# A change to a kernel

A Trainium2 kernel in raw Bass. Each change is traced through the code before it is run; then its result is given, and at the end why.

## The inputs

From the reference program:

~~~python
kernel_name = 'mk_metaformer_d1_conv_nchw256_r2_97c587'
~~~

The reference program's inputs, by name, type and shape:

~~~text
x: float32 [8, 128, 32, 32]
L0_conv_wq: float32 [256, 128, 1, 1]
L0_conv_wk: float32 [256, 128, 3, 3]
L0_conv_wv: float32 [256, 128, 3, 3]
L0_conv_mix: float32 [8, 8]
L0_conv_wo: float32 [256, 256, 1, 1]
L0_conv_bo: float32 [256]
L0_ffn_Wr: float32 [128, 8]
L0_ffn_br: float32 [8]
L0_ffn_ln_g: float32 [8, 128]
L0_ffn_ln_b: float32 [8, 128]
L0_ffn_W1: float32 [8, 128, 512]
L0_ffn_b1: float32 [8, 512]
L0_ffn_W2: float32 [8, 512, 128]
L0_ffn_b2: float32 [8, 128]
~~~

## The kernel

This version passes the check below. Parts that the changes do not touch are left out, as marked.

~~~python
import numpy as np
import concourse.bass as bass
from concourse import mybir
from contextlib import ExitStack
B, C, IMG = 8, 128, 32
TOK = IMG * IMG
HEADS, DH = 8, 32
INNER = HEADS * DH
TAPS = 9
HALFW = IMG // 2
WINO = (1, 2, 0, 3)
EXP, HID = 8, 512
SCALE = DH ** -0.5
P = 128
NB = 512
QC = 4
QT = TOK // QC
KC = TOK // P
UNITS = HEADS * QC
MROW = 3 * DH
VW = INNER + 2
HK = HID // P
NTOK = B * TOK
ROW = C + 2
WROW = (2 * HID + HK, 2 * HID + 1)
NT = 2 * NTOK // NB + EXP - 1
NFULL = 2 * (B - 1) * TOK // NB - EXP + 1
NREST = NT - NFULL
NROWS = EXP * NTOK + 8 * NB
FILL = KC * P
MW = (KC + 1) * EXP
NRK = 53
XR = 6
YR = 5
# ... lines 35 to 41 stand in the diff
    if isinstance(count, int) and count <= 0:
        return
    eng.wait_ge(sem, count)
def build(nc, x, wq, wk, wv, mix, wo, bo, wr, br, ln_g, ln_b, w1, b1, w2, b2,
          pos2, rot_cos, rot_sin, rank, out):
    f32, f32r, i32, ui32 = mybir.dt.float32, mybir.dt.float32r, mybir.dt.int32, mybir.dt.uint32
    ALU, ACT, AX = mybir.AluOpType, mybir.ActivationFunctionType, mybir.AxisListType.X
    x_d = x.rearrange("b c h w -> b c (h w)")
    out_d = out.rearrange("b c h w -> b c (h w)")
    mid_d = nc.dram_tensor("mid", (B, C, TOK), f32, kind="Internal").ap()
    rows_d = nc.dram_tensor("rows", (NROWS, ROW), f32, kind="Internal").ap()
    stk_d = nc.dram_tensor("stk", (4, 2, P, TOK), f32, kind="Internal").ap()
    yrows_d = nc.dram_tensor("yrows", (2 * NTOK, C), f32, kind="Internal").ap()
    wall_d = [nc.dram_tensor(f"wall{i}", (EXP, P, WROW[i]), f32, kind="Internal").ap() for i in range(2)]
    def f(ap):
        return ap.bitcast(f32)
    def bc(ap, shape):
        return ap.to_broadcast(shape)
    ctx = ExitStack()
    with ctx:
        attn = ExitStack()
        def sem(name):
            return ctx.enter_context(nc.semaphore(name))
        def keep(name, shape, dt):
            return ctx.enter_context(nc.sbuf_tensor(name, shape, dt))
        def a_sb(name, shape, dt):
            return attn.enter_context(nc.sbuf_tensor(name, shape, dt))
        def under(name, shape):
            with ExitStack() as early:
                return early.enter_context(nc.sbuf_tensor(name, shape, f32))
        PV = [ctx.enter_context(nc.psum_tensor(f"PV{i}", [P, NB], f32)) for i in range(2)]
        ST = [ctx.enter_context(nc.psum_tensor(f"ST{i}", [P, 2 * NB], f32)) for i in range(2)]
        MX = ctx.enter_context(nc.psum_tensor("MX", [P, 2 * NB], f32))
        def conv_bank(g):
            return ST[g % 4 // 2][:, g % 2 * NB:(g % 2 + 1) * NB]
        ident = keep("ident", [P, P], f32)
        mean_w = keep("mean_w", [P, P], f32)
        mean_c = keep("mean_c", [P, 2], f32)
        ones_row = keep("ones_row", [1, P], f32)
        vec_row = keep("vec_row", [EXP, 3, C], f32)
        b1_row = keep("b1_row", [EXP * HK, P], f32)
        wr_sb = keep("wr_sb", [C, EXP], f32)
        wr_c = keep("wr_c", [C, EXP], f32)
        br_row = keep("br_row", [1, EXP], f32)
# ... lines 86 to 107 left out
        run = keep("run", [P, EXP], f32)
# ... lines 109 to 113 left out
        xt = xr[1][:, :, :].rearrange("p a b -> p (a b)")[:, 0:TOK]
        wch = a_sb("wch", [P, 2, 3, 4, INNER], f32r)
        wcl = a_sb("wcl", [P, 2, 3, 4, INNER], f32r)
        kst = [a_sb(f"kst{i}", [MROW + 1, TOK], f32r) for i in range(2)]
        qst = [a_sb(f"qst{i}", [MROW + 1, TOK], f32r) for i in range(2)]
# ... lines 119 to 121 left out
        lnb = under("lnb", [P, 2, TOK])
        ln_s, ln_x = lnb[:, 0, :], lnb[:, 1, :]
        xh = a_sb("xh", [P, TOK], f32r)
        xl = a_sb("xl", [P, TOK], f32r)
        wqh = a_sb("wqh", [P, INNER], f32r)
        wql = a_sb("wql", [P, INNER], f32r)
        cos_sb = a_sb("cos_sb", [P, TOK], f32)
        sin_sb = a_sb("sin_sb", [P, TOK], f32)
        pos_sb = a_sb("pos_sb", [P, TOK], f32)
# ... lines 131 to 138 left out
        woh = a_sb("woh", [P, 2, 2 * C], f32r)
        wol = a_sb("wol", [P, 2, 2 * C], f32r)
        acc = a_sb("acc", [P, KC, INNER], f32)
        xg = a_sb("xg", [P, TOK], f32)
# ... lines 143 to 145 left out
        eg = tmp[:, :, :].rearrange("p a b -> p (a b)")
        rs = a_sb("rs", [P, 3, KC], f32)
        rl = a_sb("rl", [P, 2], f32)
        mix_sb = a_sb("mix_sb", [P, HEADS * HEADS], f32)
        bo_sb = a_sb("bo_sb", [P, 2], f32)
        hbo = a_sb("hbo", [P, 1], f32)
        RAWC = C * TAPS
        raw_c = [[raw1[:, 0:RAWC], raw1[:, RAWC:2 * RAWC]], [raw1[:, 2 * RAWC:3 * RAWC], raw2[:, 0:RAWC]]]
        raw_q = [raw2[:, RAWC + oc * C:RAWC + (oc + 1) * C] for oc in range(2)]
        raw_o = [raw2[:, RAWC + 2 * C + oc * INNER:RAWC + 2 * C + (oc + 1) * INNER] for oc in range(2)]
        outer = [raw2[:, 2 * RAWC + i * 3 * P:2 * RAWC + (i + 1) * 3 * P].rearrange("p (y c) -> p y c", y=3) for i in range(4)]
        middle = [E32[:, i // 2, i % 2 * 3 * P:(i % 2 + 1) * 3 * P].rearrange("p (y c) -> p y c", y=3) for i in range(4)]
        mixed = [(acc if i < 2 else raw3)[:, :, :].rearrange("p a b -> p (a b)")[:, i % 2 * 6 * P:(i % 2 + 1) * 6 * P]
                 .rearrange("p (s y c) -> p s y c", s=2, y=3) for i in range(4)]
        u32 = rt[:, :, :, :].rearrange("p a b c -> p (a b) c")
        rot_a = [E32[:, i, 0:NB] for i in range(2)]
        rot_s = [E32[:, i, NB:2 * NB] for i in range(2)]
        vt = [a_sb(f"vt{i}", [P, NB], f32) for i in range(2)]
        mix_row = vt[1][0:1, 0:HEADS * HEADS]
        oh = Eh[:, 1, 0:4, :].rearrange("p a b -> p (a b)").rearrange("p (c t) -> p c t", c=2)
        ol = El[:, 1, 0:4, :].rearrange("p a b -> p (a b)").rearrange("p (c t) -> p c t", c=2)
        oh2 = Eh[:, 0, 0:4, :].rearrange("p a b -> p (a b)").rearrange("p (c t) -> p c t", c=2)
        ol2 = El[:, 0, 0:4, :].rearrange("p a b -> p (a b)").rearrange("p (c t) -> p c t", c=2)
        attn_end = attn.pop_all()
        attn_end.close()
        cnt, tiles, cum, drop, cap = (keep(n, [P, EXP], f32) for n in ("cnt", "tiles", "cum", "drop", "cap"))
        used = keep("used", [P, EXP + 1], f32)
        jb = keep("jb", [P, NREST], f32)
        cmp = keep("cmp", [P, EXP, 2 * EXP], f32)
        cml = keep("cml", [P, EXP, EXP], f32)
        ge = keep("ge", [P, NFULL, EXP], f32)
        gd = keep("gd", [P, NFULL, EXP], f32)
        e_f = keep("e_f", [P, NFULL], f32)
        r_f = keep("r_f", [P, NFULL], f32)
        e_list = keep("e_list", [P, NT], i32)
        r_list = keep("r_list", [P, NT], i32)
        wt = [[keep(f"wt{i}{par}", [P, WROW[i]], f32r) for par in range(2)] for i in range(2)]
        xrow = [keep(f"xrow{i}", [P, 4, ROW], f32) for i in range(XR)]
        idx = [keep(f"idx{i}", [P, 4], ui32) for i in range(XR)]
        xnh = [keep(f"xnh{i}", [P, NB], f32r) for i in range(2)]
        xnl = [keep(f"xnl{i}", [P, NB], f32r) for i in range(2)]
        h32 = keep("h32", [P, 2, HK, NB], f32)
        hh = keep("hh", [P, 2, HK, NB], f32r)
# ... lines 189 to 196 stand in the diff
        Y, YT = PV[0][:, :], PV[1][:, :]
        XT = [MX[:, i * NB:(i + 1) * NB] for i in range(2)]
        TX, CB = XT
        s_const = sem("s_const")
        s_ones = sem("s_ones")
        s_negid = sem("s_negid")
        s_wload = sem("s_wload")
        s_tload = sem("s_tload")
        s_wT = sem("s_wT")
        s_wThi = sem("s_wThi")
        s_wTlo = sem("s_wTlo")
        s_mixp = sem("s_mixp")
        s_mix = sem("s_mix")
        s_xt = sem("s_xt")
        s_mean = sem("s_mean")
        s_cent = sem("s_cent")
        s_sq = sem("s_sq")
        s_var = sem("s_var")
        s_rsq = sem("s_rsq")
        s_rstd = sem("s_rstd")
        s_rbc = sem("s_rbc")
        s_xn = sem("s_xn")
        s_xhi = sem("s_xhi")
        s_xin = sem("s_xin")
        s_wa, s_wb, s_wtr = sem("s_wa"), sem("s_wb"), sem("s_wtr")
        s_u = sem("s_u")
        s_uhi = sem("s_uhi")
        s_uin = sem("s_uin")
        s_mc = sem("s_mc")
        s_ms = sem("s_ms")
        s_eo = sem("s_eo")
        s_sd = [sem(f"s_sd{i}") for i in range(2)]
        s_cv = sem("s_cv")
        s_rot = sem("s_rot")
        s_rf = sem("s_rf")
        s_rr = sem("s_rr")
        s_rhi = sem("s_rhi")
        s_rlo = sem("s_rlo")
        s_stk = [sem(f"s_stk{i}") for i in range(2)]
        s_vhi = sem("s_vhi")
        s_vlo = sem("s_vlo")
        s_mx = sem("s_mx")
        s_red = sem("s_red")
# ... lines 240 to 260 left out
        s_rx = sem("s_rx")
        s_rt = sem("s_rt")
        s_xr = sem("s_xr")
        s_lg = sem("s_lg")
        s_rk = sem("s_rk")
        s_fac = sem("s_fac")
        s_nx = sem("s_nx")
        s_rd = sem("s_rd")
        s_re = sem("s_re")
        s_mk = sem("s_mk")
        s_px = sem("s_px")
        s_pr = sem("s_pr")
        s_slot = sem("s_slot")
        s_xc = sem("s_xc")
        s_sc = [sem(f"s_sc{i}") for i in range(2)]
        t_vec = sem("t_vec")
        t_col = sem("t_col")
        t_colv = sem("t_colv")
        t_lnb = sem("t_lnb")
        t_raw = sem("t_raw")
        t_b1 = sem("t_b1")
        t_wst = sem("t_wst")
        t_wo = sem("t_wo")
        t_rx = sem("t_rx")
        t_xr = sem("t_xr")
        t_whi = sem("t_whi")
        t_wlo = sem("t_wlo")
        t_cst = sem("t_cst")
        t_lk = sem("t_lk")
        t_list = sem("t_list")
        t_x = [sem(f"t_x{i}") for i in range(XR)]
        t_w = [[sem(f"t_w{i}{par}") for par in range(2)] for i in range(2)]
        t_xt = sem("t_xt")
        t_xnh, t_xnl = sem("t_xnh"), sem("t_xnl")
        t_h = sem("t_h")
        t_gl = sem("t_gl")
        t_hh = sem("t_hh")
        t_hh1 = sem("t_hh1")
        t_hl = sem("t_hl")
        t_y = sem("t_y")
        t_ye = sem("t_ye")
        t_yt = sem("t_yt")
        t_yw = sem("t_yw")
# ... lines 304 to 313 stand in the diff
        def last_split(hf):
            return (oh2, ol2) if hf == 1 else (oh, ol)
        def table(t, g):
            if g < 4:
                return t[:, g % 2 * NB:(g % 2 + 1) * NB]
            return t[:, :].rearrange("p (t two) -> p two t", two=2)[:, g % 2, :]
        block = ctx.enter_context(nc.Block())
        @block.sync
        def _(sp):
            sp.dma_start(xt, x_d[0, :, :]).then_inc(s_xt, 16)
            for w, d in enumerate((wk, wv)):
                for oc in range(2):
                    sp.dma_start(raw_c[w][oc], d.rearrange("o c y x -> o (c y x)")[oc * P:(oc + 1) * P, :]).then_inc(s_wload, 16)
            for oc in range(2):
                sp.dma_start(raw_q[oc], wq.rearrange("o c y x -> o (c y x)")[oc * P:(oc + 1) * P, :]).then_inc(s_wload, 16)
                sp.dma_start(raw_o[oc], wo.rearrange("o c y x -> o (c y x)")[oc * P:(oc + 1) * P, :]).then_inc(s_wload, 16)
            sp.dma_start(pos_sb[:, :], pos2).then_inc(s_tload, 16)
            sp.dma_start(cos_sb[:, :], rot_cos).then_inc(s_tload, 16)
            sp.dma_start(sin_sb[:, :], rot_sin).then_inc(s_tload, 16)
            sp.dma_start(mix_row[:, :], mix.rearrange("h g -> (h g)").rearrange("(a n) -> a n", a=1)).then_inc(s_tload, 16)
            sp.dma_start(bo_sb[:, :], bo.rearrange("(a p) -> p a", p=P), allow_slow_non_contiguous=True).then_inc(s_tload, 16)
            sp.dma_start(vec_row[:, 0, :], ln_g).then_inc(t_vec, 16)
            sp.dma_start(vec_row[:, 1, :], ln_b).then_inc(t_vec, 16)
            sp.dma_start(b1_row[:, :], b1.rearrange("e (k p) -> (e k) p", p=P)).then_inc(t_vec, 16)
            sp.dma_start(vec_row[:, 2, :], b2).then_inc(t_vec, 16)
            sp.dma_start(wr_sb[:, :], wr).then_inc(t_vec, 16)
            sp.dma_start(br_row[:, :], br.rearrange("(a n) -> a n", a=1)).then_inc(t_vec, 16)
            sp.dma_start(rank_row[:, :], rank).then_inc(t_vec, 16)
            def stacks(b, h):
                par, c, r = h % 2, h // 4, h % 4 * DH
                if h > 0:
                    wait(sp, s_st, b * 64 + 8 * h - 8)
                for row, part in enumerate((2, 3, 2)):
                    sp.dma_start(f(kst[par][row * DH:(row + 1) * DH, :]), stk_d[part, c, r:r + DH, :]).then_inc(s_stk[par], 16)
                for row, part in enumerate((0, 0, 1)):
                    sp.dma_start(f(qst[par][row * DH:(row + 1) * DH, :]), stk_d[part, c, r:r + DH, :]).then_inc(s_stk[par], 16)
            def spill(b, g):
                kind, c, hf = g // 4, g % 4 // 2, g % 2
                wait(sp, s_rlo, b * 8 + g + 1)
                sp.dma_start(stk_d[2 * kind:2 * kind + 2, c, :, hf * NB:(hf + 1) * NB].rearrange("a p t -> p a t"),
                             rt[:, g % 2, :, :]).then_inc(s_sd[g % 2], 16)
            def spilled(b, groups):
                there = b * 64 + 16 * groups
# ... lines 357 to 367 left out
            def raw_weights(w):
                for i in range(2):
                    e = 2 * w + i
                    sp.dma_start(rt[:, i, 0, :], w1[e, :, :]).then_inc(t_raw, 16)
                    sp.dma_start(rt[:, i, 1, :].rearrange("p (k d) -> p k d", d=C),
# ... lines 373 to 418 left out
                batch(b)
            wait(sp, s_cv, 20 * B)
            def load_x(j):
                wait(sp, t_yw, j - XR + 1)
                wait(sp, t_ix, j - XR + 1)
                r = sp.value_load(r_list[0:1, j:j + 1], min_val=0, max_val=NROWS - NB)
                sp.dma_start(xrow[j % XR][:, :, :].rearrange("p i c -> p (i c)"),
                             rows_d[bass.ds(r, NB), :].rearrange("(p i) c -> p (i c)", i=4)).then_inc(t_x[j % XR], 16)
            def load_w(i, j):
                e = sp.value_load(e_list[0:1, j:j + 1], min_val=0, max_val=EXP - 1)
                sp.dma_start(f(wt[i][j % 2][:, :]), wall_d[i][bass.ds(e, 1), :, :].rearrange("a p w -> p (a w)")
                             ).then_inc(t_w[i][j % 2], 16)
            def load_mid(i):
                half = slice(i % 2 * NB, (i % 2 + 1) * NB)
                sp.dma_start(mid_sb[:, i // 2, half], mid_d[i // 2, :, half]).then_inc(t_mid, 16)
            wait(sp, t_list, 2)
            wait(sp, t_wst, 16 * (8 * EXP // 2 + 2))
            for j in range(2):
                load_w(0, j)
            load_w(1, 0)
            for i in range(2):
                wait(sp, s_sc[i], 16 * KC * (B - 1))
            for j in range(XR - 2):
                load_x(j)
            for j in range(NT):
                if j == NFULL - XR + 2:
                    wait(sp, t_list, 4)
                if j + 2 < NT:
                    wait(sp, t_gl, 4 * j + 4)
                    load_w(0, j + 2)
                ahead = j + XR - 2
                if ahead < NFULL or NFULL + 1 < ahead < NT:
                    load_x(ahead)
                if ahead == NFULL + 1:
                    for i in range(2):
                        wait(sp, s_sc[i], 16 * KC * B)
                    for i in range(2):
                        load_x(NFULL + i)
                if j + 1 < NT:
                    wait(sp, t_ye, j)
                    load_w(1, j + 1)
                if j == 6:
                    store_mid(B - 1, 2 * B - 1)
# ... lines 462 to 488 stand in the diff
            pool.wait_ge(s_const, 1)
            nc.gpsimd.affine_select(out=ident[:, :], in_=ident[:, :], compare_op=ALU.not_equal, fill=1.0,
                                    base=0, pattern=[[-1, P]], channel_multiplier=1).then_inc(s_const, 1)
            nc.gpsimd.memset(mean_w[:, :], 1.0 / C).then_inc(s_const, 1)
            nc.gpsimd.memset(mean_c[:, :], 1.0 / C).then_inc(s_const, 1)
            nc.gpsimd.memset(ones_row[:, :], 1.0).then_inc(s_const, 1)
            for t in (uh, ul):
                for at in (0, HALFW + NB):
                    nc.gpsimd.memset(f(t[:, :, at:at + HALFW]), 0.0)
            nc.gpsimd.memset(f(ones_sq[:, :]), 1.0).then_inc(s_const, 1)
            nc.gpsimd.memset(f(vh[:, :, INNER:VW]), 1.0).then_inc(s_const, 1)
            nc.gpsimd.memset(tmp[:, :, :], 0.0).then_inc(s_acc, 2)
            nc.gpsimd.memset(f(mask[:, :]), 0.0).then_inc(s_const, 1)
            nc.gpsimd.memset(f(xr[0][:, :, :]), 0.0).then_inc(s_const, 1)
            nc.gpsimd.memset(vt[0][:, 0:P], 1.0).then_inc(s_const, 1)
            pool.wait_ge(s_const, 10)
            nc.gpsimd.affine_select(out=vt[0][:, 0:P], in_=vt[0][:, 0:P], compare_op=ALU.is_gt, fill=0.0,
                                    base=0, pattern=[[1, P]], channel_multiplier=-1).then_inc(s_tri, 1)
            nc.gpsimd.iota(code[:, :, :], [[-NTOK, 2], [-P, KC]], base=2 * NTOK, channel_multiplier=-1,
                           allow_small_or_imprecise_dtypes=True).then_inc(s_tri, 1)
            nc.gpsimd.iota(ebase[:, :], [[NTOK, EXP]], base=0, channel_multiplier=0,
                           allow_small_or_imprecise_dtypes=True).then_inc(s_tri, 1)
            nc.gpsimd.iota(thr[:, :], [[NB, 2 * EXP]], base=0, channel_multiplier=0,
                           allow_small_or_imprecise_dtypes=True).then_inc(t_cst, 1)
            nc.gpsimd.iota(jt[:, :], [[1, NFULL]], base=0, channel_multiplier=0,
                           allow_small_or_imprecise_dtypes=True).then_inc(t_cst, 1)
            nc.gpsimd.memset(ltri[:, :, :], 1.0).then_inc(t_cst, 1)
            pool.wait_ge(t_cst, 3)
            nc.gpsimd.affine_select(out=ltri[:, :, :], in_=ltri[:, :, :], compare_op=ALU.is_ge, fill=0.0,
                                    base=0, pattern=[[1, EXP], [-1, EXP]], channel_multiplier=0).then_inc(t_cst, 1)
            def outer_sums():
                pool.wait_ge(s_wload, 16 * 8)
                for i in range(4):
                    g = raw_c[i // 2][i % 2].rearrange("o (c y x) -> o y x c", y=3, x=3)
                    nc.gpsimd.tensor_tensor(outer[i], g[:, :, 0, :], g[:, :, 2, :], ALU.add).then_inc(s_wa, 1)
            def mix_input(n):
                even, odd = (ln_x.rearrange("p (y x two) -> p two y x", y=IMG, two=2)[:, i, :, :] for i in range(2))
                u = [u32[:, i, :].rearrange("p (y x) -> p y x", x=HALFW) for i in range(4)]
                last = HALFW - 1
                pool.wait_ge(s_xn, n * 3 + 3)
                w = n - 1 - WPREP
                if 0 <= w < EXP // 2:
                    pool.wait_ge(t_wlo, 4 * w + 4)
# ... lines 532 to 553 left out
            def row_pair(n):
                nc.gpsimd.tensor_copy(xr[1][:, :, 0:C], xr[0][:, :, 0:C]).then_inc(s_xc, 1)
# ... lines 556 to 592 left out
            def index(j):
# ... lines 594 to 596 left out
                nc.gpsimd.tensor_scalar(idx[j % XR][:, :], xrow[j % XR][:, :, C], -1.0, float(2 * NTOK),
                                        ALU.mult, ALU.add).then_inc(t_ix, 1)
            def send(j):
                wait(pool, t_yw, j + 1)
                wait(pool, t_ix, j + 1)
                for i in range(4):
                    nc.gpsimd.indirect_dma_start(
                        out=yrows_d[:, :], out_offset=bass.IndirectOffsetOnAxis(ap=idx[j % XR][:, i:i + 1], axis=0),
                        in_=yrow[j % YR][:, i, :], in_offset=None, bounds_check=2 * NTOK - 1, oob_is_err=False
# ... lines 606 to 621 left out
        for w in range(2):
            for oc in range(2):
                for t3 in range(3):
                    cols = (slice(None), w, t3, slice(None), slice(oc * P, (oc + 1) * P))
# ... lines 626 to 630 left out
        for kk in range(2):
            cols = (slice(None), kk, slice(None))
# ... lines 633 to 636 left out
        def _(pe):
            def mm(o, w, m, start, stop):
                return nc.tensor.matmul(o, w, m, start=start, stop=stop)
            def split3(o, wh, wl, mh, ml, start, stop):
                mm(o, wh, ml, start, False)
                mm(o, wl, mh, False, False)
                return mm(o, wh, mh, False, stop)
            def weights(gs):
                for g in gs:
# ... lines 646 to 650 left out
                    for i, s in enumerate(srcs):
                        last = nc.tensor.transpose(conv_bank(g)[:, i * P:(i + 1) * P], s, ident[:, :])
                    last.then_inc(s_wT, 1)
            def prepare(n, k):
# ... lines 655 to 660 left out
                if k in (2, 3):
                    mm(MX[:, 0:NB], mean_w[:, :], xt[:, (k - 2) * NB:(k - 1) * NB], True, True).then_inc(s_mean, 1)
                if k == 4:
                    wait(pe, s_sq, n + 1)
                    for j in range(KC):
                        last = mm(MX[:, 2 * j:2 * j + 2], ln_s[:, j * P:(j + 1) * P], mean_c[:, :], True, True)
                    last.then_inc(s_var, 1)
                if k in (5, 6):
# ... lines 669 to 673 left out
                    for j in range(KC // 2):
                        last = mm(MX[:, j * P:(j + 1) * P], rs[:, 1, 4 * i + j:4 * i + j + 1].to_broadcast([P, P]),
                                  ident[:, :], True, True)
# ... lines 677 to 691 left out
            def conv(b, cg, i):
                comp, kind, cols = WINO[i], cg // 2, slice(cg % 2 * P, (cg % 2 + 1) * P)
# ... lines 694 to 704 left out
                if kind == 0:
                    inner, edge = slice(0, NB - HALFW), slice(HALFW, NB)
                    wh, wl = (t[:, 0, :, comp, cols] for t in (wch, wcl))
                    mh, ml = (t[:, comp, HALFW:HALFW + NB] for t in (uh, ul))
                    mm(o, wh[:, 1, :], ml, True, False)
                    mm(o, wl[:, 1, :], mh, False, False)
                    split3(o[:, edge], wh[:, 0, :], wl[:, 0, :], mh[:, inner], ml[:, inner], False, False)
                    split3(o[:, inner], wh[:, 2, :], wl[:, 2, :], mh[:, edge], ml[:, edge], False, False)
                    mm(o, wh[:, 1, :], mh, False, True).then_inc(s_cv, 1)
                else:
                    for half in range(2):
                        oh_ = o[:, half * INNER:(half + 1) * INNER]
                        for dy in range(3):
                            at = (2 * (cg - 2) + half) * P + dy * HALFW
# ... lines 719 to 721 left out
            def out_transpose(n, hf):
                if hf == 0:
                    wait(pe, s_acc, (n + 1) * 2 * UNITS + 2)
                for c in range(2):
                    if hf == 1:
                        wait(pe, s_olo, n * 4 + c + 1)
                    for j in range(4):
                        last = nc.tensor.transpose(PV[c][:, j * P:(j + 1) * P],
                                                   acc[:, 4 * hf + j, c * P:(c + 1) * P], ident[:, :])
                    last.then_inc(s_tr, 1)
            def out_project(n, hf):
# ... lines 733 to 735 left out
                for o in range(2):
                    for c in range(2):
                        cols = slice(o * P, (o + 1) * P)
# ... lines 739 to 741 left out
            def route_in(n):
                wait(pe, s_gate, n * 2 + 2)
                for j in range(KC):
                    last = nc.tensor.transpose(MX[:, j * P:(j + 1) * P], xg[:, j * P:(j + 1) * P], ident[:, :])
                last.then_inc(s_rx, 1)
                for j in range(KC):
                    last = mm(PV[0][:, j * EXP:(j + 1) * EXP], xg[:, j * P:(j + 1) * P], wr_c[:, :], True, True)
                last.then_inc(s_rt, 1)
            def prefix(n, red=None):
# ... lines 751 to 756 left out
                mm(o[:, 0:MW], tri[:, :], mask[:, :], True, False)
                for i in range(1, KC + 1):
                    last = mm(o[:, i * EXP:MW], ones_sq[:, :], mask[:, 0:MW - i * EXP], False, i == KC)
                last.then_inc(s_px, 1)
            def bias_through(w, red):
                wait(pe, t_raw, 64 * (w + 1))
                wait(pe, s_red, red)
                for i in range(2):
                    for k in range(HK):
                        last = mm(MX[:, i * HK + k:i * HK + k + 1], rt[:, i, 0, k * P:(k + 1) * P],
                                  vec_col[:, 1, 2 * w + i:2 * w + i + 1], True, True)
                last.then_inc(t_lnb, 1)
            def last_transpose(r):
# ... lines 770 to 774 left out
                for j in range(4):
                    last = nc.tensor.transpose(CB[:, j * P:(j + 1) * P], acc[:, 4 * hf + j, c * P:(c + 1) * P], ident[:, :])
                last.then_inc(s_tr, 1)
            def last_project(hf, o):
# ... lines 779 to 785 left out
                cols = slice(o * P, (o + 1) * P)
# ... lines 787 to 789 left out
            def last_rows(half):
                if half == 0:
# ... lines 792 to 794 left out
                for j in range(4):
                    at = (4 * half + j) * P
                    last = nc.tensor.transpose(CB[:, j * P:(j + 1) * P], xg[:, at:at + P], ident[:, :])
                last.then_inc(t_rx, 1)
            def last_logits():
                wait(pe, t_xr, 2)
                for j in range(KC):
                    last = mm(CB[:, j * EXP:(j + 1) * EXP], xg[:, j * P:(j + 1) * P], wr_c[:, :], True, True)
                last.then_inc(s_rt, 1)
            def max_scores(n, k, p, head=None):
                st, q, _ = par_of(k)
# ... lines 806 to 811 left out
                for i in range(2):
                    last = mm(MX[:, i * NB:(i + 1) * NB], qst[st][0:MROW, q * QT + p * P:q * QT + (p + 1) * P],
                              kst[st][0:MROW, i * NB:(i + 1) * NB], True, True)
                last.then_inc(s_mx, 1)
            def max_row(n, k):
                wait(pe, s_red, 2 * n + 2)
                for p in range(2):
                    last = mm(MX[0:1, p * P:(p + 1) * P], mcol[:, k % 2, p:p + 1], negid[:, :], True, True)
                last.then_inc(s_mt, 1)
            def scores(n, k, p, first=None):
                st, q, _ = par_of(k)
# ... lines 823 to 829 left out
                for j in range(4):
                    jc = 4 * p + j
                    last = mm(ST[p][:, j * QT:(j + 1) * QT], kst[st][:, jc * P:(jc + 1) * P],
                              qst[st][:, q * QT:(q + 1) * QT], True, True)
                last.then_inc(s_st, 1)
            def values(n, k, p, jcs, low=None):
                e = k % 2
                hi, lo = ([t[:, e, jc, p * P:(p + 1) * P] for jc in range(KC)] for t in (Eh, El))
                for jc in jcs:
# ... lines 839 to 842 left out
                    mm(PV[p][:, 0:VW], hi[jc], vh[:, jc, :], jc == 0, False)
                if low is not None:
                    pe.wait_ge(s_vlo, low)
                for jc in jcs:
                    mm(PV[p][:, 0:INNER], hi[jc], vl[:, jc, :], False, False)
                for jc in jcs:
                    if p == 0 and jc % 4 == 0:
                        wait(pe, s_lo, 2 * n + jc // 4 + 1)
                    last = mm(PV[p][:, 0:VW], lo[jc], vh[:, jc, :], False, jc == KC - 1)
                if KC - 1 in jcs:
                    last.then_inc(s_pv, 1)
            def x_transpose(j):
# ... lines 855 to 858 left out
                for i in range(4):
                    last = nc.tensor.transpose(TX[:, i * P:(i + 1) * P], xrow[j % XR][:, i, 0:C], ident[:, :])
# ... lines 861 to 948 left out
            prepare(0, 4)
            pe.wait_ge(s_wload, 16 * 8)
            weights(range(0, 3))
            prepare(0, 5)
            prepare(0, 6)
            weights(range(3, len(setup)))
            pe.wait_ge(s_tload, 16 * 5)
            mm(PV[0][:, 0:HEADS * HEADS], ones_row[:, :], mix_row[:, :], True, True).then_inc(s_mixp, 1)
            pe.wait_ge(t_vec, 16 * 7)
            for i in range(3):
                nc.tensor.transpose(PV[1][:, i * EXP:(i + 1) * EXP], vec_row[:, i, :], ident[0:EXP, 0:EXP])
            nc.tensor.transpose(PV[1][:, 32:64], b1_row[:, :], ident[0:EXP * HK, 0:EXP * HK])
            mm(PV[1][:, 64:64 + EXP], ones_row[:, :], br_row[:, :], True, True)
            mm(PV[1][:, 96:96 + EXP], mean_w[:, :], wr_sb[:, :], True, True)
            mm(PV[1][:, 80:80 + EXP], ones_row[:, :], rank_row[:, :], True, True).then_inc(t_col, 1)
            pe.wait_ge(s_wTlo, len(setup))
            batch(0)
            for b in range(1, B):
                batch(b)
            def hidden(j):
                w = wt[0][j % 2]
                wait(pe, t_w[0][j % 2], 16 * (j // 2 + 1))
                wait(pe, t_xnl, j + 1)
                if j == 0:
                    wait(pe, s_ex, 2 * UNITS * B)
                for k in range(HK):
                    wait(pe, t_gl, 4 * j - 3 + k)
                    split3(H[k], w[:, k * P:(k + 1) * P], w[:, HID + k * P:HID + (k + 1) * P],
                           xnh[j % 2][:, :], xnl[j % 2][:, :], True, True).then_inc(t_h, 1)
            def y_transpose(j):
                wait(pe, t_ye, j + 1)
                wait(pe, t_yw, j)
                for i in range(4):
                    last = nc.tensor.transpose(YT[:, i * P:(i + 1) * P], yev[j % 2][:, i * P:(i + 1) * P], ident[:, :])
                last.then_inc(t_yt, 1)
            def project(j):
                w = wt[1][j % 2]
                wait(pe, t_w[1][j % 2], 16 * (j // 2 + 1))
                wait(pe, t_ye, j)
                for k in range(HK):
                    if k % 2 == 0:
                        wait(pe, t_hl, 2 * j + k // 2 + 1)
                    last = split3(Y, w[:, k * P:(k + 1) * P], w[:, HID + k * P:HID + (k + 1) * P],
# ... lines 992 to 1003 stand in the diff
                if at == (0, "split"):
                    last_transpose(0)
                if at == (0, "hidden"):
                    last_transpose(1)
                if at == (0, "out"):
                    last_transpose(2)
                if at == (1, "hidden"):
                    last_transpose(3)
                if at == (1, "out"):
                    last_project(0, 1)
                if at == (2, "hidden"):
                    last_project(0, 0)
                if at == (2, "out"):
                    last_project(1, 1)
                if at == (3, "hidden"):
                    last_project(1, 0)
                if at == (3, "out"):
                    last_rows(0)
                if at == (4, "hidden"):
                    last_rows(1)
                if at == (4, "out"):
                    last_logits()
                if at == (8, "hidden"):
                    prefix(B - 1)
            hidden(0)
            for j in range(NT):
                if j + 2 < NT:
                    x_transpose(j + 2)
                between(j, "split")
                if j + 1 < NT:
                    hidden(j + 1)
                between(j, "hidden")
                if j > 0:
                    y_transpose(j - 1)
                project(j)
                between(j, "out")
            y_transpose(NT - 1)
            for t in range(2 * B):
                combine(t)
        @block.scalar
        def _(act):
            def copy(o, i, func=ACT.Copy, **kw):
                return nc.scalar.activation(o, i, func, **kw)
            act.wait_ge(s_const, 7)
            copy(negid[:, :], ident[:, :], scale=-1.0).then_inc(s_negid, 1)
            act.wait_ge(s_tri, 1)
            copy(tri[:, :], vt[0][:, 0:P]).then_inc(s_trir, 1)
            def weights(gs):
                for g in gs:
                    hi, _, srcs = setup[g]
# ... lines 1054 to 1096 left out
            def row_copy(n, k):
                st, q, _ = par_of(k)
# ... lines 1099 to 1105 left out
            def row_transposed(n):
# ... lines 1107 to 1109 left out
                copy(xr[0][:, :, 0:C], MX[:, :].rearrange("p (a c) -> p a c", c=C)).then_inc(s_xr, 1)
            def row_norm(n, g):
                wait(act, s_fac, n + 1)
                copy(xr[0][:, g, 0:C], xr[0][:, g, 0:C], ACT.Identity, bias=shift[:, g:g + 1],
# ... lines 1114 to 1213 left out
            def last_row_half(half):
                wait(act, t_rx, half + 1)
                for i in range(2):
                    wait(act, s_sc[i], 16 * KC * (B - 1))
                copy(xr[0][:, 4 * half:4 * half + 4, 0:C], CB.rearrange("p (a c) -> p a c", c=C)).then_inc(t_xr, 1)
            def gelus(j):
                i = j % 2
                for k in range(HK):
# ... lines 1222 to 1225 left out
                    copy(h32[:, i, k, :], H[k], ACT.Gelu, bias=f(wt[0][i][:, 2 * HID + k:2 * HID + k + 1])).then_inc(t_gl, 1)
                    if k == 2:
                        wait(act, t_gl, 4 * j + 2)
                        copy(hh[:, i, 0:2, :].rearrange("p a b -> p (a b)"),
                             h32[:, i, 0:2, :].rearrange("p a b -> p (a b)")).then_inc(t_hh, 1)
# ... lines 1231 to 1270 left out
        def _(dve):
# ... lines 1272 to 1280 left out
            def rsqrt(v, y, t, variance, eps, chain, base, done):
                steps = [lambda: ts(v, variance, eps, None, ALU.add),
                         lambda: ts(y.bitcast(i32), v.bitcast(i32), -0.5, float(0x5f3759df), ALU.mult, ALU.add)]
                for _ in range(3):
# ... lines 1285 to 1291 left out
            def prepare(n, k):
                half = slice((k - 2) % 3 * NB, ((k - 2) % 3 + 1) * NB)
                if k in (2, 3):
                    wait(dve, s_mean, n * 2 + k - 1)
                    tt(ln_x[:, half], xt[:, half], MX[:, 0:NB], ALU.subtract).then_inc(s_cent, 1)
# ... lines 1297 to 1299 left out
                if k in (5, 6):
                    wait(dve, s_rbc, n * 2 + k - 4)
                    tt(ln_x[:, half], ln_x[:, half], MX[:, 0:NB], ALU.mult).then_inc(s_xn, 1)
# ... lines 1303 to 1309 left out
            def mixed_lo(n, h):
                at = (slice(None), slice(2 * h, 2 * h + 2), slice(HALFW, HALFW + NB))
# ... lines 1312 to 1352 left out
            def gate(n, hf):
                cols = slice(hf * NB, (hf + 1) * NB)
# ... lines 1355 to 1362 left out
            def v_lo(b, g):
                cp, odd = g // 2, g % 2
                at = (slice(None), slice(4 * odd + 2 * cp, 4 * odd + 2 * cp + 2), slice(0, INNER))
# ... lines 1366 to 1370 left out
            def exp_lo(n, k, p):
                wait(dve, s_ex, 2 * n + p + 1)
                at = (slice(None), k % 2, slice(4 * p, 4 * p + 4), slice(None))
# ... lines 1374 to 1387 left out
            all3 = (slice(None),) * 3
# ... lines 1389 to 1395 left out
            def route(n, s):
                base = n * NRK
                var, r1, factor = bmv[:, :, 1], ny[:, 0:KC], ny[:, KC:2 * KC]
                if 1 <= s <= 4:
# ... lines 1400 to 1403 left out
                    for j in range(2 * s - 2, 2 * s):
                        nc.vector.bn_stats(bst[:, j, :], xr[0][:, j, 0:C]).then_inc(s_rk, 1)
# ... lines 1406 to 1481 left out
                if s == 39:
                    wait(dve, s_rk, base + 44)
                    nc.vector.reciprocal(xr[0][:, :, C + 1], r_s[:, :]).then_inc(s_rk, 1)
                if s == 40:
                    wait(dve, s_rk, base + 45)
                    tt(xr[1][:, :, C + 1], r_e[:, :], xr[0][:, :, C + 1], ALU.mult).then_inc(s_rk, 1)
                    nc.vector.tensor_copy(xr[0][:, :, C], code[:, 0, :]).then_inc(s_rk, 1)
                    nc.vector.tensor_copy(xr[1][:, :, C], code[:, 1, :]).then_inc(s_rk, 1)
                if s == 41:
                    wait(dve, s_rk, base + 48)
                    ts(code[:, :, :], code[:, :, :], float(-TOK), None, ALU.add).then_inc(s_rk, 1)
# ... lines 1493 to 1510 left out
            def bias_add(w):
                at = slice(2 * HK * w, 2 * HK * (w + 1))
# ... lines 1513 to 1518 left out
            def full_tiles(s):
# ... lines 1520 to 1535 left out
                if s == 5:
                    dve.wait_ge(t_lk, 5)
                    ts(drop[:, :], tiles[:, :], float(-NB), float(NTOK), ALU.mult, ALU.add).then_inc(t_lk, 1)
# ... lines 1539 to 1560 left out
            def rest_tiles(s):
                rest = (slice(None), slice(0, NREST), slice(None))
# ... lines 1563 to 1578 left out
                if s == 5:
                    dve.wait_ge(t_lk, 21)
                    tt(cum[:, :], cum[:, :], cap[:, :], ALU.subtract).then_inc(t_lk, 1)
                    ts(drop[:, :], tiles[:, :], float(-NB), float(NTOK), ALU.mult, ALU.add).then_inc(t_lk, 1)
# ... lines 1583 to 1706 left out
            dve.wait_ge(s_xin, 1)
            nc.vector.memset(acc[:, :, :], 0.0).then_inc(s_nrm, 2)
            dve.wait_ge(t_col, 1)
            nc.vector.tensor_copy(vec_col[:, :, :].rearrange("p a e -> p (a e)"), PV[1][:, 0:3 * EXP])
            nc.vector.tensor_copy(br_sb[:, :], PV[1][:, 64:64 + EXP])
            dve.wait_ge(s_tri, 3)
            nc.vector.tensor_copy(run[:, :], ebase[:, :]).then_inc(s_pr, 1)
            tt(wr_c[:, :], wr_sb[:, :], PV[1][:, 96:96 + EXP], ALU.subtract)
            nc.vector.tensor_copy(rank_sb[:, :], PV[1][:, 80:80 + EXP])
            nc.vector.tensor_copy(b1_col[:, :], PV[1][:, 32:64]).then_inc(t_colv, 1)
            batch(0)
            for b in range(1, B):
                batch(b)
            def last_lo(r):
                hi, lo = last_split(r // 2)
                wait(dve, s_ohi, B * 4 - 4 + r + 1)
                tt(lo[:, r % 2, :], CB, f(hi[:, r % 2, :]), ALU.subtract).then_inc(s_olo, 1)
            def last_gate(hf, step):
                cols_, base = slice(hf * NB, (hf + 1) * NB), (B - 1) * 4 + hf * 2
                if step == 0:
                    wait(dve, s_eg, B * 2 - 1 + hf)
                    ts(eg[:, :], eg[:, :], 1.0, 0.5, ALU.add, ALU.mult).then_inc(s_gch, 1)
                else:
                    wait(dve, s_gch, base + 1)
                    wait(dve, t_wo, 2 * hf + 2)
                    stt(eg[:, :], CB, bo_sb[:, 0:1], eg[:, :], ALU.add, ALU.mult).then_inc(s_gch, 1)
                    wait(dve, s_gch, base + 2)
                    wait(dve, s_xg, B * 16)
                    tt(xg[:, cols_], xg[:, cols_], eg[:, :], ALU.add).then_inc(s_gate, 1)
            def gelu_lo(j, half):
                i = j % 2
                low, exact, high = (t[:, i, 2 * half:2 * half + 2, :].rearrange("p a b -> p (a b)") for t in (hl, h32, hh))
                if half == 0:
                    wait(dve, t_hh, j + 1)
                else:
                    wait(dve, t_gl, 4 * j + 4)
                    nc.vector.tensor_copy(high, exact).then_inc(t_hh1, 1)
                    wait(dve, t_hh1, j + 1)
                tt(low, exact, f(high), ALU.subtract).then_inc(t_hl, 1)
            def weight_out(j):
                wait(dve, t_yt, j + 1)
                if j >= YR:
                    wait(dve, t_sc[j % YR], 64 * (j // YR))
# ... lines 1750 to 1763 stand in the diff
            def between(j, point):
                at = (j, point)
                if at == (0, "split"):
                    last_lo(0)
                if at == (0, "weight"):
                    last_lo(1)
                if at == (1, "split"):
                    last_lo(2)
                if at == (1, "weight"):
                    last_lo(3)
                if at == (2, "split"):
                    last_gate(0, 0)
                if at == (2, "weight"):
                    last_gate(0, 1)
                if at == (3, "split"):
                    last_gate(1, 0)
                if at == (3, "weight"):
                    last_gate(1, 1)
                if at == (4, "weight"):
                    steps(1, 2)
                if at == (5, "split"):
                    logits(B - 1)
                    steps(3, 4)
                if at == (5, "weight"):
                    steps(5, 8)
                if at == (6, "split"):
                    steps(9, 15)
                if at == (6, "weight"):
                    steps(16, 20)
                if at == (7, "split"):
                    steps(21, 28)
                if at == (7, "weight"):
                    steps(29, 33)
                if at == (8, "weight"):
                    steps(37, 37)
                if at == (9, "split"):
                    steps(38, 44)
                if at == (9, "weight"):
                    for s in range(0, 3):
                        rest_tiles(s)
                if at == (10, "split"):
                    for s in range(3, 10):
                        rest_tiles(s)
# ... lines 1807 to 1824 left out
def position_tables():
    one = np.float32
    half = C // 2
    inv = (1.0 / np.power(one(10000.0), np.arange(0, half, 2, dtype=one) / one(half))).astype(one)
    seq = np.linspace(-1.0, 1.0, IMG, dtype=one)
    sinu = seq[None, :] * inv[:, None]
    part_w = np.broadcast_to(sinu[:, None, :], (C // 4, IMG, IMG))
    part_h = np.broadcast_to(sinu[:, :, None], (C // 4, IMG, IMG))
    s = np.concatenate([part_w, part_h], axis=0)
    pos2 = one(2.0) * np.concatenate([np.sin(s), np.cos(s)], axis=0).reshape(C, TOK)
# ... lines 1835 to 1838 left out
    ang = np.concatenate([xs, ys], axis=-1).reshape(TOK, DH // 2)
# ... lines 1840 to 1845 left out
def kernel(**inputs):
# ... lines 1847 to 1858 left out
    args.append(nc.dram_tensor("out_0_dram", (B, C, IMG, IMG), _mybir.dt.float32, kind="ExternalOutput").ap())
# ... lines 1860 to 1862 left out
~~~

## The check

Each version is built for the chip and then run in the instruction-level simulator with its race detector on. The run must end, and the outputs must be finite and agree with the reference within bounds. A version can fail by a data race, a semaphore race, a deadlock, NaN or inf, wrong values, a read of memory that it has not written, or a refusal by the build. The simulator fills memory that was never written with NaN and refuses most reads of bytes that still belong to an earlier tile.

## Change 1, to the kernel above

~~~diff
--- before.py
+++ after.py
@@ -35,7 +35,7 @@
 WPREP = 2
 PAIRED = 8
 SPREAD = [8, 8, 8, 9, 9, 9, 10, 10, 10, 11, 11, 11, 12, 12, 12, 13]
-GAP = 400
+GAP = 400 + 4 * NB
 def first(b):
     return isinstance(b, int) and b == 0
 def wait(eng, sem, count):
@@ -189,8 +189,10 @@
         hl = keep("hl", [P, 2, HK, NB], f32r)
         yev = [keep(f"yev{i}", [P, NB], f32) for i in range(2)]
         yrow = [keep(f"yrow{i}", [P, 4, C], f32) for i in range(YR)]
-        y12 = [[keep(f"y{c}_{i}", [P, 4, C], f32) for c in range(2)] for i in range(4)]
-        ob = [keep(f"ob{i}", [P, NB], f32)[:, :] for i in range(4)]
+        y_more = keep("y_more", [P, 4, TOK], f32)
+        y12 = [[f(t)[:, i, :, :].rearrange("p a b -> p (a b)")[:, c * TOK:(c + 1) * TOK] for c in range(2)]
+               for t in (h32, hh, hl) for i in range(2)]
+        y12 += [[y_more[:, 2 * i + c, :] for c in range(2)] for i in range(2)]
         keep("gap", [P, GAP], f32)
         mid_sb = keep("mid_sb", [P, B, TOK], f32)
         H = [ST[k // 2][:, k % 2 * NB:(k % 2 + 1) * NB] for k in range(HK)]
@@ -304,10 +306,10 @@
         t_ix = sem("t_ix")
         t_sc = [sem(f"t_sc{i}") for i in range(YR)]
         t_mid = sem("t_mid")
-        t_c = [sem(f"t_c{i}") for i in range(4)]
+        t_c = [sem(f"t_c{b}") for b in range(B)]
         t_cs = sem("t_cs")
         t_ob = sem("t_ob")
-        t_out = [sem(f"t_out{i}") for i in range(4)]
+        t_out = sem("t_out")
         def par_of(k):
             k %= 2 * QC
             return k // QC, k % QC, k % 2
@@ -462,27 +464,20 @@
                     wait(sp, s_mid, 32 * B)
                 if j >= NFULL and j < NFULL + 2 * B:
                     load_mid(j - NFULL)
-            def load_y(t):
-                b, hf = t // 2, t % 2
-                wait(sp, t_cs, t - 3)
+            def load_y(b):
                 for c in range(2):
-                    at = c * NTOK + b * TOK + hf * NB
-                    sp.dma_start(y12[t % 4][c].rearrange("p i d -> p (i d)"),
-                                 yrows_d[at:at + NB, :].rearrange("(p i) d -> p (i d)", i=4)).then_inc(t_c[t % 4], 16)
-            def store(t):
-                b, hf = t // 2, t % 2
-                wait(sp, t_ob, t + 1)
-                sp.dma_start(out_d[b, :, hf * NB:(hf + 1) * NB], ob[t % 4]).then_inc(t_out[t % 4], 16)
+                    at = c * NTOK + b * TOK
+                    sp.dma_start(y12[b][c], yrows_d[at:at + TOK, :].rearrange("(p i) d -> p (i d)", i=KC)).then_inc(t_c[b], 16)
+            def store(b):
+                wait(sp, t_ob, 2 * b + 2)
+                sp.dma_start(out_d[b, :, :], mid_sb[:, b, :]).then_inc(t_out, 16)
             for i in range(YR):
                 wait(sp, t_sc[i], 64 * ((NT + YR - 1 - i) // YR))
-            for t in range(4):
-                load_y(t)
-            for t in range(2 * B):
-                if t + 4 < 2 * B:
-                    load_y(t + 4)
-                store(t)
-            for i in range(4):
-                sp.wait_ge(t_out[i], 16 * 4)
+            for b in range(B):
+                load_y(b)
+            for b in range(B):
+                store(b)
+            sp.wait_ge(t_out, 16 * B)
         @block.gpsimd
         def _(pool):
             nc.gpsimd.memset(ident[:, :], 0.0).then_inc(s_const, 1)
@@ -992,12 +987,14 @@
                                   hh[:, j % 2, k, :], hl[:, j % 2, k, :], k == 0, k == HK - 1)
                 last.then_inc(t_y, 1)
             def combine(t):
-                wait(pe, t_c[t % 4], 32 * (t // 4 + 1))
+                b, half = t // 2, t % 2
+                wait(pe, t_c[b], 32)
                 wait(pe, t_ob, t - 1)
                 for i in range(4):
-                    o = XT[t % 2][:, i * P:(i + 1) * P]
-                    mm(o, y12[t % 4][0][:, i, :], ident[:, :], True, False)
-                    last = mm(o, y12[t % 4][1][:, i, :], ident[:, :], False, True)
+                    o = XT[half][:, i * P:(i + 1) * P]
+                    at = slice((4 * half + i) * C, (4 * half + i + 1) * C)
+                    mm(o, y12[b][0][:, at], ident[:, :], True, False)
+                    last = mm(o, y12[b][1][:, at], ident[:, :], False, True)
                 last.then_inc(t_cs, 1)
             def between(j, point):
                 at = (j, point)
@@ -1750,14 +1747,12 @@
                 w = xrow[j % XR][:, :, C + 1:C + 2].to_broadcast([P, 4, C])
                 tt(yrow[j % YR][:, :, :], YT.rearrange("p (i d) -> p i d", d=C), w, ALU.mult).then_inc(t_yw, 1)
             def add_out(t):
-                b, hf = t // 2, t % 2
+                b, half = t // 2, t % 2
                 wait(dve, t_cs, t + 1)
                 if t == 0:
                     wait(dve, t_mid, 16 * 2 * B)
-                if t >= 4:
-                    wait(dve, t_out[t % 4], 16 * (t // 4))
-                tt(ob[t % 4].rearrange("c (p i) -> c i p", i=4), XT[t % 2].rearrange("c (i p) -> c i p", i=4),
-                   mid_sb[:, b, hf * NB:(hf + 1) * NB].rearrange("c (p i) -> c i p", i=4), ALU.add).then_inc(t_ob, 1)
+                o = mid_sb[:, b, :].rearrange("c (p i) -> c i p", i=KC)[:, 4 * half:4 * half + 4, :]
+                tt(o, XT[half].rearrange("c (i p) -> c i p", i=4), o, ALU.add).then_inc(t_ob, 1)
             def steps(a, z):
                 for s in range(a, z + 1):
                     route(B - 1, s)
~~~

### Trace

1. The diff, hunk by hunk.
 - `GAP` grows by `4 * NB` floats per partition.
 - The buffers `y12` (8 tiles) and `ob` (4 tiles) go. `y_more` is added, and the new `y12` is 8 batches by 2 views over `h32`, `hh`, `hl` and `y_more`.
 - `t_c` becomes 8 semaphores and `t_out` becomes one.
 - SP: `load_y(b)` and `store(b)` work on whole batches, with no slot reuse and no `t_cs` wait.
 - PE: `combine(t)` reads columns of `y12[b][c]` into `XT[half]`.
 - DVE: `add_out(t)` adds in place in `mid_sb` and drops the `t_out` wait.

2. Space, per partition. Removed: `y12` 8 * 4 * 128 * 4 = 16384 bytes, and `ob` 4 * 2048 = 8192, together 24576. Added: `y_more` 4 * 1024 * 4 = 16384, and the gap 2048 * 4 = 8192, together 24576. Net growth is zero, and `mid_sb` keeps its address, so its overlap with the closed attention tensors is unchanged. `y_more` covers exactly the bytes of the old `y12`. One semaphore is added in total (8 removed, 9 added); the printed ones plus about 25 for the omitted lines come to roughly 140 of the 256 on the core, of which some are reserved.

3. View shapes. `h32`, `hh` and `hl` are `[P, 2, HK, NB]`. One `i` is 4 * 512 = 2048 columns, and `c * TOK:(c + 1) * TOK` takes 0..1023 and 1024..2047. Three tensors times two `i` make batches 0..5. `y_more[:, 2 * i + c, :]` gives batches 6 and 7, with rows 0..3. Eight entries, none overlapping. The views of `hh` and `hl` are bitcast to f32, so both matmul operands stay f32 beside `ident`. Is `f(t)` on a tensor rather than a sliced access legal? The printed uses of `f` take slices; `f` only calls `bitcast`. The printed lines do not settle this, and nothing there forbids it.

4. Do the new loads hit `h32`, `hh` or `hl` while still in use? NT = 32 + 7 = 39. SP first waits `t_sc[i]` at `64 * ((NT + YR - 1 - i) // YR)`: for i = 3, 40 // 5 = 8 scatters (j = 3, 8, ..., 38), and for i = 4, 39 // 5 = 7 (4, ..., 34). So all 39 sends are complete. Send 38 waits `t_yw >= 39`. `weight_out(38)` waits `t_yt >= 39`, from `y_transpose(38)`, which waits `t_ye >= 39` and stands after `project(38)` on PE. The Trainium skill's tensor engine page says matmuls start and complete in program order, so the last reads of `hh` and `hl` are over. `h32` is last read by `gelu_lo(38, 1)`, whose `t_hl` is awaited by `project(38)` at k = 2 (2 * 38 + 2 = 78). ACT's read of `h32` for `hh` is closed by `t_hh` ahead of `gelu_lo(38, 0)`. The chain reaches every old reader and writer.

5. Does anything write those tiles after the loads? `hidden`, `gelus` and `gelu_lo` end at j = 38. `combine` only reads `y12`. Each view is loaded once, so the removed `wait(sp, t_cs, t - 3)` has nothing left to guard.

6. Load contents. `yrows_d[at:at + TOK, :]` with `(p i) d -> p (i d)`, i = KC = 8, places tokens 8p..8p+7 on partition p, 1024 columns, matching the `[P, TOK]` view. `at` runs from 0 to NTOK + 7 * 1024 = 15360, and +1024 = 16384 = 2 * NTOK, in bounds. The rows are landed because of the `t_sc` waits.

7. `t_c[b]`: two DMAs, 32 in all, on a semaphore of their own, and `combine` waits 32. The Trainium skill's DMA page warns of early engine increments from a later DMA filling a count; here 32 is the full sum of both, so no partial count can meet it.

8. `combine` by hand. t = 0: b = 0, half = 0, columns 0..511. t = 1: columns 512..1023. t = 15: b = 7, half = 1. Output block i at column p holds y[p, (4 * half + i) * C + c], the value of channel c at token 8p + 4 * half + i. The first matmul of each block starts and the second accumulates at once, and earlier blocks in the bank are already complete when a start clears the bits. Their data stays.

9. PSUM reuse. `combine(t)` waits `t_ob >= t - 1`, that is, `add_out(t - 2)`, which read the same `XT` half. t = 2 waits 1, t = 15 waits 14. DVE reads `XT[half]` while PE writes the other bank. The first use of the banks follows the same waits as before.

10. `add_out`. `mid_sb[:, b, :]` as `c (p i) -> c i p` with i = 8, sliced 4 * half to +4, names tokens 8p + 4 * half + i: the same order as step 8. Shapes are [128, 4, 128] on all three operands, with one PSUM input. The in-place output has exactly the input's access pattern, and `tensor_tensor` has no 2-port mode per the Trainium skill's VectorE page, so elements are not read after an out-of-order write.

11. Could `add_out(0)` and `add_out(1)` collide in `mid_sb`? Their elements interleave but are disjoint: 8p..8p+3 against 8p+4..8p+7. No DVE wait separates them. Would a detector working by ranges object? Route step 40 writes `xr[1][:, :, C + 1]` and then `xr[1][:, :, C]` with no wait between, interleaved in the same way, and that stands in a passing version. Nothing is shared byte for byte.

12. Is `mid_sb` loaded before the add? NFULL = 28 - 7 = 21, so `load_mid` 0..15 runs at j = 21..36, below 39. DVE waits `t_mid` 256 = 16 * 16 at t = 0, before any write, and this covers every batch.

13. `store(b)` waits `t_ob >= 2b + 2`, both halves of b; b = 7 waits 16, the final value. The DMA reads `mid_sb[:, b, :]`, which later adds for b + 1 do not touch, so the dropped `t_out` waits guarded only the vanished `ob` slots. The final `t_out` wait is 128 = 8 * 16, all stores. Token order in `mid_sb` is natural, so `out_d[b]` is right.

14. Progress. SP issues all 16 loads without waiting on PE, PE follows `t_c`, DVE follows `t_cs`, and stores follow `t_ob`; no cycle. The DVE loop over `add_out` lies in lines left out, and the name and argument range are unchanged.

15. Weighing. No fault was met. The riskiest new access is the load into the `h32`/`hh`/`hl` views; it is closed by the `t_sc` waits through `t_yw`, `t_yt` and `t_hl`. Residual doubt rests on `f(t)` of a whole tensor and on the interleaved in-place adds. The forecast is a pass.

Verdict before the run: it passes the check (chance of passing: 87 in 100).

### Result

The version passed the check. It also gave the right result on a Trainium2 chip.

## Why change 1 passed

A near version failed with a data race:

~~~text
RaceCondition: Single-core race (core 0)
WRITE(hl) without proper synchronization with prior op WRITE(hl) that updates t_c0 to 16, but this WRITE only waited on t_c0 >= 0. Both are SDMA packets (numbered per (queue, engine) ring, over the whole run, in the order their producers registered them): prior is packets on HWDGE queue of SP (qSPDynamicHW) engines 0,1,2,3,4,5,6,7,8,9,10,11,12,13,14,15 (#751 on engine 0); current is packets on HWDGE queue of SP (qSPDynamicHW) engines 0,1,2,3,4,5,6,7,8,9,10,11,12,13,14,15 (#753 on engine 0): same ring (engine 0), but no packet from #751 up to (not including) #753 carries DMB or WB, and a bit on [cut]
[cut]
~~~

From that version to this one:

~~~diff
--- before.py
+++ after.py
@@ -191,7 +191,7 @@
         yrow = [keep(f"yrow{i}", [P, 4, C], f32) for i in range(YR)]
         y_more = keep("y_more", [P, 4, TOK], f32)
-        y12 = [(f(t)[:, i, :, :].rearrange("p a b -> p (a b)")[:, c * TOK:(c + 1) * TOK] for c in range(2))
+        y12 = [[f(t)[:, i, :, :].rearrange("p a b -> p (a b)")[:, c * TOK:(c + 1) * TOK] for c in range(2)]
                for t in (h32, hh, hl) for i in range(2)]
-        y12 = [tuple(pair_) for pair_ in y12] + [(y_more[:, 2 * i, :], y_more[:, 2 * i + 1, :]) for i in range(2)]
+        y12 += [[y_more[:, 2 * i + c, :] for c in range(2)] for i in range(2)]
         keep("gap", [P, GAP], f32)
         mid_sb = keep("mid_sb", [P, B, TOK], f32)
~~~

The easiest place to break is the aliasing of `y12`. Six batches share `h32`, `hh` and `hl`, and `load_y` fills all eight batches with no wait between loads, so every view must name its own bytes. The line that secures this is the inner list `[[f(t)[:, i, :, :]... for c in range(2)] for t ... for i ...]`, which is evaluated while `t` and `i` hold each pair's values.

The near version used a generator, `(... for c in range(2))`, consumed later by `tuple(pair_) for pair_ in y12`. By Python's late binding, all six then used the last values, `t = hl` and `i = 1`. Batches 0 to 5 shared the same two 1024-column views, both inside the i = 1 part of `hl`. The message fits: a WRITE(hl) follows a WRITE(hl) that raised `t_c0` to 16, although batch 0 belongs in `h32`. The pair is likely the c = 0 loads of batches 0 and 1; the second waited only for `t_c0 >= 0`. The DMA skill page gives the rule: DMAs on one queue are not ordered without a completion wait.

Reuse of the old tiles is guarded by SP's `t_sc` waits. These cover all 39 sends, behind `t_yw`, `t_yt`, `t_ye` and the last matmuls.

The trace in hindsight. The forecast was right. Steps 3 to 5 decide it: eight distinct view pairs, each loaded once, after the old readers end. Recounted: NT = 39, waits of 8 and 7 scatters, `t_hl` = 78, and 24576 bytes removed and added. Step 3 found the views distinct but did not ask when `t` and `i` are bound, which is the near version's fault. Step 4 leans on left-out lines for the `t_sc` and `t_ye` increments, step 14 on the left-out `add_out` loop, and step 2 on an estimated semaphore count. The pass settles the doubts about `f(t)` on a whole tensor and, for the checker, the interleaved in-place adds; the chip gave the right result too.

To carry over. When a change builds a table of buffer views in nested comprehensions, check whether each inner expression is evaluated at once or lazily, and list the tensor and index each entry finally names, above all when loads into them have no wait between.
